# A change to a kernel

A Trainium2 kernel in Tile. Each change is traced through the code before it is run; then its result is given, and at the end why.

## The kernel

This version passes the check below.

~~~python
import math
from contextlib import ExitStack
import numpy as np
import concourse.bass as bass
import concourse.tile as tile
from concourse import mybir
from concourse.masks import make_identity
F32 = mybir.dt.float32
I32 = mybir.dt.int32
AF = mybir.ActivationFunctionType
ALU = mybir.AluOpType
PSUM = bass.MemoryType.PSUM
DRAM = bass.MemoryType.DRAM
S = 128
C = 192
CH = 96
GROUP = 6
NC = 16
L = S // 2 + 1
LO, HI = 19, 109
WIN = HI - LO
DI = 384
NJ = DI // 128
NS = 16
RANK = 12
T = 512
ROWS = 8
PIECE = ROWS * S
NPIECE = S // ROWS
TWO_PI_HI = 6.28125
TWO_PI_MID = 0.0019350051879882812
TWO_PI_LO = 2.0 * math.pi - TWO_PI_HI - TWO_PI_MID
ROUND = 12582912.0
PI_F32 = 3.1415925
def _bc(ap, axis, n):
    a = ap.unsqueeze(axis)
    shape = list(a.shape)
    shape[axis] = n
    return a.to_broadcast(shape)
def _group_stats(nc, small, psum, g_ones, mv, out, eps):
    ps = psum.tile([CH, 512], F32, name="ps")
    nc.tensor.matmul(ps[:, 0:2], g_ones, mv[:, :, 0], start=True, stop=True)
    nc.vector.tensor_scalar(out[:, :, 0], ps[:, 0:2], 1.0 / GROUP, None, ALU.mult)
    d = small.tile([CH, 2], F32, name="gs_d")
    nc.vector.tensor_sub(d, mv[:, :, 0], out[:, :, 0])
    nc.vector.tensor_mul(d, d, d)
    nc.vector.tensor_add(d, d, mv[:, :, 1])
    ps2 = psum.tile([CH, 512], F32, name="ps")
    nc.tensor.matmul(ps2[:, 0:2], g_ones, d, start=True, stop=True)
    v = small.tile([CH, 2], F32, name="gs_v")
    nc.vector.tensor_scalar(v, ps2[:, 0:2], 1.0 / GROUP, eps, ALU.mult, ALU.add)
    nc.scalar.activation(v, v, AF.Sqrt)
    nc.vector.reciprocal(out[:, :, 1], v)
def _polar(nc, pool, re, im, n):
    def tmp():
        return pool.tile([128, NC * L], F32, name="u")[:, 0:n]
    mag, b = tmp(), tmp()
    nc.scalar.activation(mag, re, AF.Square)
    nc.scalar.activation(b, im, AF.Square)
    nc.gpsimd.tensor_add(mag, mag, b)
    nc.scalar.activation(mag, mag, AF.Sqrt)
    ax, ay, big, pha = b, tmp(), tmp(), tmp()
    nc.scalar.activation(ax, re, AF.Abs)
    nc.scalar.activation(ay, im, AF.Abs)
    nc.vector.tensor_tensor(big, ax, ay, ALU.max)
    nc.vector.tensor_scalar(big, big, 1e-37, None, ALU.max)
    nc.vector.tensor_tensor(pha, ax, ay, ALU.min)
    nc.vector.reciprocal(big, big)
    nc.vector.tensor_mul(pha, pha, big)
    nc.vector.tensor_tensor(ax, ay, ax, ALU.is_gt)
    nc.scalar.activation(pha, pha, AF.Arctan)
    nc.vector.tensor_scalar(ay, pha, -1.0, math.pi / 2, ALU.mult, ALU.add)
    nc.vector.copy_predicated(pha, ax.bitcast(I32), ay)
    nc.vector.tensor_scalar(ax, re, 0.0, None, ALU.is_lt)
    nc.vector.tensor_scalar(ay, pha, -1.0, math.pi, ALU.mult, ALU.add)
    nc.vector.copy_predicated(pha, ax.bitcast(I32), ay)
    nc.vector.scalar_tensor_tensor(
        pha.bitcast(I32), im.bitcast(I32), -2147483648, pha.bitcast(I32),
        ALU.bitwise_and, ALU.bitwise_or,
    )
    return mag, pha
def _from_polar(nc, pool, half_pi, mag, pha, n):
    def tmp():
        return pool.tile([128, NC * L], F32, name="u")[:, 0:n]
    k, co = tmp(), tmp()
    nc.vector.tensor_scalar(k, pha, 1.0 / (2.0 * math.pi), ROUND, ALU.mult, ALU.add)
    nc.vector.tensor_scalar(k, k, -ROUND, None, ALU.add)
    for part in (TWO_PI_HI, TWO_PI_MID, TWO_PI_LO):
        nc.vector.scalar_tensor_tensor(pha, k, -part, pha, ALU.mult, ALU.add)
    nc.vector.tensor_scalar(pha, pha, PI_F32, -PI_F32, ALU.min, ALU.max)
    nc.scalar.activation(co, pha, AF.Abs)
    nc.scalar.activation(co, co, AF.Sin, bias=half_pi, scale=-1.0)
    nc.scalar.activation(pha, pha, AF.Sin)
    nc.vector.tensor_mul(pha, pha, mag)
    nc.vector.tensor_mul(mag, co, mag)
    return mag, pha
def layer0(tc, x, xmid, st2, w):
    nc = tc.nc
    B = x.shape[0]
    with ExitStack() as ctx:
        def pool(name, bufs, **kw):
            return ctx.enter_context(tc.tile_pool(name=name, bufs=bufs, **kw))
        cp = pool("l0c", 1)
        dram = pool("l0d", 2, space=DRAM)
        xp = pool("l0x", 5)
        xnp = pool("l0n", 2)
        sp = pool("l0s", 2)
        imp = pool("l0i", 2)
        zp = pool("l0z", 2)
        up = pool("l0u", 10)
        qp = pool("l0q", 1)
        psA = pool("l0p", 4, space=PSUM)
        psB = pool("l0r", 2, space=PSUM)
        def const(name):
            src = w[name]
            t = cp.tile(list(src.shape), F32, name="c_" + name)
            nc.sync.dma_start(out=t, in_=src)
            return t
        g_ones, w1T, w2T, c0T, c0b = (const(k) for k in ("g_ones", "w1T", "w2T", "c0T", "c0b"))
        bd, bdb, rm = const("bd"), const("bdb"), const("rowmask")
        fr_cat, fr_lhs, fi_cat = const("fr_cat"), const("fr_lhs"), const("fi_cat")
        rf_cat, rf_lhs, ri_cat, ri_out = (const(k) for k in ("rf_cat", "rf_lhs", "ri_cat", "ri_out"))
        half_pi = cp.tile([128, 1], F32, name="half_pi")
        nc.vector.memset(half_pi, math.pi / 2)
        magC = cp.tile([128, 18, WIN + 2], F32, name="magC")
        nc.vector.memset(magC, 0.0)
        dmag = []
        zrow = cp.tile([1, S], F32, name="zrow")
        nc.vector.memset(zrow, 0.0)
        for i in range(min(2, B)):
            d = dram.tile([NC * S + 2, S], F32, name=f"dmag{i}", bufs=1)
            nc.sync.dma_start(out=d[0:1, :], in_=zrow)
            nc.sync.dma_start(out=d[NC * S + 1 : NC * S + 2, :], in_=zrow)
            dmag.append(d)
        def split(v):
            return v.rearrange("(t p) f -> p t f", p=CH)
        def load(b, p):
            xt = xp.tile([CH, 2, PIECE], F32, name="xt")
            src = x[b].rearrange("c h w -> c (h w)")[:, p * PIECE : (p + 1) * PIECE]
            nc.sync.dma_start(out=xt, in_=split(src))
            return xt
        def bn(st, p, xt):
            for t in range(2):
                for q in range(PIECE // 512):
                    nc.vector.bn_stats(
                        st[:, t, p * (PIECE // 512) + q, :], xt[:, t, q * 512 : (q + 1) * 512]
                    )
        def bn_done(st, out):
            mv = sp.tile([CH, 2, 2], F32, name="mv")
            for t in range(2):
                nc.vector.bn_aggr(mv[:, t, :], st[:, t, :, :])
            _group_stats(nc, sp, psA, g_ones, mv, out, 1e-5)
        def normalized(xt, gst):
            xn = xnp.tile([CH, 2, PIECE], F32, name="xn")
            for t in range(2):
                nc.vector.tensor_scalar(
                    xn[:, t, :], xt[:, t, :], gst[:, t, 0:1], gst[:, t, 1:2],
                    ALU.subtract, ALU.mult,
                )
            return xn
        def analyse(xT, c0, cat, lhs, nl, g):
            z = zp.tile([128, 2, 4, S], F32, name="z")[:, :, :, 0:nl]
            for q in range(2):
                ps = psA.tile([128, 512], F32, name="ps")
                v = ps[:, 0 : 4 * nl].rearrange("p (c r l) -> p c r l", c=2, r=2)
                for cc in range(2):
                    nc.tensor.matmul(
                        v[:, cc].rearrange("p r l -> p (r l)"), xT[:, c0 + 4 * g + 2 * q + cc, :],
                        cat, start=True, stop=True,
                    )
                nc.scalar.copy(z[:, :, 2 * q : 2 * q + 2, :], v.rearrange("p c r l -> p r c l"))
            out = []
            for first, second in ((0, 2), (1, 0)):
                ps = psA.tile([128, 512], F32, name="ps")
                v = ps[:, 0 : 4 * nl].rearrange("p (c l) -> p c l", c=4)
                nc.tensor.matmul(v, lhs[:, first, :], z[:, 0], start=True, stop=False)
                nc.tensor.matmul(v, lhs[:, second, :], z[:, 1], start=False, stop=True)
                out.append(ps[:, 0 : 4 * nl])
            return out
        def spectrum(xT, c0, cat, lhs, nl, groups):
            n = 4 * nl * len(groups)
            re = up.tile([128, NC * L], F32, name="u")[:, 0:n]
            im = up.tile([128, NC * L], F32, name="u")[:, 0:n]
            for i, g in enumerate(groups):
                pr, pi = analyse(xT, c0, cat, lhs, nl, g)
                at = slice(4 * nl * i, 4 * nl * (i + 1))
                nc.scalar.copy(re[:, at], pr)
                nc.vector.tensor_scalar(im[:, at], pi, 0.0, None, ALU.add)
                yield
            return _polar(nc, up, re, im, n)
        def by_row(d, c0, nch):
            return d[c0 * S : (c0 + nch) * S, :].rearrange("(c k) l -> k c l", k=S)
        def linear(i, rhs, n):
            ps = psA.tile([128, 512], F32, name="ps")
            nc.tensor.matmul(ps[:, 0:n], bd[:, i, :], rhs, start=True, stop=True)
            return ps[:, 0:n]
        def analysis(b, got):
            st = sp.tile([CH, 2, NPIECE * (PIECE // 512), 6], F32, name="st")
            for p in range(NPIECE):
                bn(st, p, load(b, p))
                yield
            gst = sp.tile([CH, 2, 2], F32, name="gst")
            bn_done(st, gst)
            xT = imp.tile([128, 2 * NC, S], F32, name="img")
            for p in range(NPIECE):
                xn = normalized(load(b, p), gst)
                ps = psA.tile([128, 512], F32, name="ps")
                v = ps[:, 0 : ROWS * 2 * NC].rearrange("p (r c) -> p r c", r=ROWS)
                for r in range(ROWS):
                    for t in range(2):
                        nc.tensor.matmul(
                            v[:, r, :], xn[:, t, r * S : (r + 1) * S], w1T[:, t, NC:],
                            start=t == 0, stop=t == 1,
                        )
                nc.any.tensor_copy(
                    xT[:, :, p * ROWS : (p + 1) * ROWS], v.rearrange("p r c -> p c r")
                )
                yield
            got.update(gst=gst, xT=xT)
        def branches(b, got):
            xT = got["xT"]
            dm = dmag[b % len(dmag)]
            dp = dram.tile([NC * S, S], F32, name="dp")
            for half in range(2):
                mag, pha = yield from spectrum(
                    xT, 0, fr_cat, fr_lhs, S, (2 * half, 2 * half + 1)
                )
                for src, dst in ((mag, dm[1 : NC * S + 1, :]), (pha, dp)):
                    nc.sync.dma_start(
                        out=by_row(dst, 8 * half, 8), in_=src.rearrange("k (c l) -> k c l", c=8)
                    )
            dh = [dram.tile([NC * S, L], F32, name=f"dh{i}") for i in range(2)]
            polar = yield from spectrum(xT, NC, rf_cat, rf_lhs, L, range(4))
            for src, dst in zip(polar, dh):
                nc.sync.dma_start(
                    out=by_row(dst, 0, NC), in_=src.rearrange("k (c l) -> k c l", c=NC)
                )
            magQ = qp.tile([128, 18, S], F32, name="magQ")
            nc.sync.dma_start(
                out=magQ[:, 1:17, :], in_=dm[1 : NC * S + 1, :].rearrange("(p r) l -> p r l", r=16)
            )
            nc.sync.dma_start(
                out=magQ[:, 0:1, :], in_=dm[0 : NC * S, :].rearrange("(p r) l -> p r l", r=16)[:, 0:1, :]
            )
            nc.sync.dma_start(
                out=magQ[:, 17:18, :],
                in_=dm[2 : NC * S + 2, :].rearrange("(p r) l -> p r l", r=16)[:, 15:16, :],
            )
            nc.vector.tensor_tensor(
                magC[:, :, 1 : WIN + 1], magQ[:, :, LO:HI], _bc(rm[:, 0, :], 2, WIN), ALU.mult
            )
            nc.vector.tensor_tensor(
                magQ[:, 1:17, LO:HI], magQ[:, 1:17, LO:HI], _bc(rm[:, 1, 1:17], 2, WIN), ALU.mult
            )
            df = [dram.tile([NC * S, S], F32, name=f"df{i}") for i in range(2)]
            dpv = dp.rearrange("(p r) l -> p (r l)", r=16)
            for half in range(2):
                n = 8 * S
                mo = up.tile([128, NC * L], F32, name="u")[:, 0:n]
                po = up.tile([128, NC * L], F32, name="u")[:, 0:n]
                ph = up.tile([128, NC * L], F32, name="u")[:, 0:n]
                nc.sync.dma_start(out=ph, in_=dpv[:, half * n : (half + 1) * n])
                for q in range(2):
                    r0 = 8 * half + 4 * q
                    at = slice(512 * q, 512 * (q + 1))
                    psf = linear(9, magQ[:, 1 + r0 : 5 + r0, :], 512)
                    pss = psA.tile([128, 512], F32, name="ps")
                    v = pss[:, 0 : 4 * WIN].rearrange("p (r l) -> p r l", r=4)
                    for tap in range(9):
                        i, j = divmod(tap, 3)
                        nc.tensor.matmul(
                            v, bd[:, tap, :], magC[:, r0 + i : r0 + i + 4, j : j + WIN],
                            start=tap == 0, stop=tap == 8,
                        )
                    f = zp.tile([128, 4, S], F32, name="f")
                    s = zp.tile([128, 4, WIN], F32, name="s")
                    nc.scalar.activation(
                        f, psf.rearrange("p (r l) -> p r l", r=4), AF.Identity, bias=bdb[:, 1:2]
                    )
                    fc = f[:, :, LO:HI]
                    rows = slice(1 + r0, 5 + r0)
                    nc.vector.tensor_tensor(fc, fc, _bc(rm[:, 1, rows], 2, WIN), ALU.mult)
                    nc.vector.scalar_tensor_tensor(
                        s, v, bdb[:, 0:1], _bc(rm[:, 0, rows], 2, WIN), ALU.add, ALU.mult
                    )
                    nc.vector.tensor_add(fc, fc, s)
                    nc.scalar.activation(
                        mo[:, at], linear(10, f, 512), AF.Identity, bias=bdb[:, 2:3]
                    )
                    nc.scalar.activation(
                        po[:, at], linear(11, ph[:, at], 512), AF.Identity, bias=bdb[:, 3:4]
                    )
                    yield
                for src, dst in zip(_from_polar(nc, up, half_pi, mo, po, n), df):
                    nc.sync.dma_start(
                        out=dst.rearrange("(p r) l -> p (r l)", r=16)[:, half * n : (half + 1) * n],
                        in_=src,
                    )
            n = NC * L
            di = [dram.tile([NC * S, L], F32, name=f"di{i}") for i in range(2)]
            inner = []
            for src in dh:
                t = up.tile([128, NC * L], F32, name="u")
                nc.sync.dma_start(out=t, in_=src.rearrange("(p r) l -> p (r l)", r=16))
                for q in range(4):
                    at = slice(4 * L * q, 4 * L * (q + 1))
                    nc.scalar.activation(
                        t[:, at], linear(12, t[:, at], 4 * L), AF.Identity, bias=bdb[:, 4:5]
                    )
                inner.append(t)
                yield
            for src, dst in zip(_from_polar(nc, up, half_pi, *inner, n), di):
                nc.sync.dma_start(out=dst.rearrange("(p r) l -> p (r l)", r=16), in_=src)
            img = imp.tile([128, 2 * NC, S], F32, name="img")
            for half in range(2):
                fq = [up.tile([128, NC * L], F32, name="u")[:, 0 : 8 * S] for _ in range(2)]
                fq = [t.rearrange("k (c l) -> k c l", c=8) for t in fq]
                for t, src in zip(fq, df):
                    nc.sync.dma_start(out=t, in_=by_row(src, 8 * half, 8))
                for q in range(4):
                    z = zp.tile([128, 2, 2, S], F32, name="zi")
                    ps = psA.tile([128, 512], F32, name="ps")
                    v = ps.rearrange("p (c r l) -> p c r l", c=2, r=2)
                    for cc in range(2):
                        for r in range(2):
                            nc.tensor.matmul(
                                v[:, cc], fq[r][:, 2 * q + cc, :], fi_cat[:, r], start=r == 0, stop=r == 1
                            )
                    nc.scalar.copy(z, v)
                    ps = psA.tile([128, 512], F32, name="ps")
                    v = ps.rearrange("p (c r l) -> p c r l", c=2, r=2)
                    for cc in range(2):
                        for r in range(2):
                            nc.tensor.matmul(
                                v[:, cc], z[:, cc, r, :], fi_cat[:, r], start=r == 0, stop=r == 1
                            )
                    sq = zp.tile([128, 2, 2, S], F32, name="sq")
                    nc.scalar.activation(sq, v, AF.Square)
                    c = 8 * half + 2 * q
                    nc.gpsimd.tensor_add(img[:, c : c + 2, :], sq[:, :, 0, :], sq[:, :, 1, :])
                    yield
            nc.scalar.activation(img[:, 0:NC, :], img[:, 0:NC, :], AF.Sqrt)
            hq = [up.tile([128, NC * L], F32, name="u") for _ in range(2)]
            hq = [t.rearrange("k (c l) -> k c l", c=NC) for t in hq]
            for t, src in zip(hq, di):
                nc.sync.dma_start(out=t, in_=by_row(src, 0, NC))
            for q in range(4):
                po4 = psA.tile([128, 512], F32, name="ps")
                for e in range(2):
                    z = zp.tile([128, 2, 2, S], F32, name="zi")
                    ps = psA.tile([128, 512], F32, name="ps")
                    v = ps.rearrange("p (c r l) -> p c r l", c=2, r=2)
                    for cc in range(2):
                        for r in range(2):
                            nc.tensor.matmul(
                                v[0:L, cc], hq[r][:, 4 * q + 2 * e + cc, :], ri_cat[:, r],
                                start=r == 0, stop=r == 1,
                            )
                    nc.scalar.copy(z[0:L], v[0:L])
                    for cc in range(2):
                        for r in range(2):
                            at = slice((2 * e + cc) * S, (2 * e + cc + 1) * S)
                            nc.tensor.matmul(
                                po4[:, at], z[0:L, cc, r, :], ri_out[:, r, :], start=r == 0, stop=r == 1
                            )
                nc.vector.tensor_copy(
                    img[:, NC + 4 * q : NC + 4 * q + 4, :], po4.rearrange("p (c l) -> p c l", c=4)
                )
                yield
            dimg = dram.tile([2 * NC, S, S], F32, name="dimg")
            nc.sync.dma_start(out=dimg.rearrange("c h w -> h c w"), in_=img)
            got.update(dimg=dimg)
        def synthesis(b, got):
            gst, dimg = got["gst"], got["dimg"]
            st = sp.tile([CH, 2, NPIECE * (PIECE // 512), 6], F32, name="st")
            dflat = dimg.rearrange("c h w -> c (h w)")
            for p in range(NPIECE):
                xt = load(b, p)
                xn = normalized(xt, gst)
                cat = qp.tile([3 * NC, PIECE], F32, name="cat", bufs=2)
                nc.sync.dma_start(out=cat[NC:, :], in_=dflat[:, p * PIECE : (p + 1) * PIECE])
                x0 = qp.tile([NC, PIECE], F32, name="x0", bufs=2)
                for q in range(PIECE // 512):
                    at = slice(q * 512, (q + 1) * 512)
                    ps = psA.tile([128, 512], F32, name="ps")
                    for t in range(2):
                        nc.tensor.matmul(
                            ps[0:NC], w1T[:, t, 0:NC], xn[:, t, at], start=t == 0, stop=t == 1
                        )
                    nc.scalar.copy(x0[:, at], ps[0:NC])
                    ps = psA.tile([128, 512], F32, name="ps")
                    nc.tensor.matmul(ps[0:NC], c0T, x0[:, at], start=True, stop=True)
                    nc.scalar.activation(cat[0:NC, at], ps[0:NC], AF.Identity, bias=c0b)
                    pr = psB.tile([CH, 2, 512], F32, name="pr")
                    for t in range(2):
                        nc.tensor.matmul(
                            pr[:, t, :], w2T[:, t * CH : (t + 1) * CH], cat[:, at], start=True, stop=True
                        )
                    nc.vector.tensor_add(xt[:, :, at], xt[:, :, at], pr)
                bn(st, p, xt)
                nc.gpsimd.dma_start(
                    out=split(xmid[b][:, p * PIECE : (p + 1) * PIECE]), in_=xt
                )
            bn_done(st, st2[:, b])
        got = [{} for _ in range(B)]
        for _ in analysis(0, got[0]):
            pass
        for b in range(B):
            ahead = analysis(b + 1, got[b + 1]) if b + 1 < B else iter(())
            for _ in branches(b, got[b]):
                next(ahead, None)
            for _ in ahead:
                pass
            synthesis(b, got[b])
def layer1(tc, xmid, out, st2, w, n_tok=S * S):
    nc = tc.nc
    B = len(xmid)
    NCHUNK = n_tok // T
    G = 2
    LEAD, LAG = 5, 3
    with ExitStack() as ctx:
        def pool(name, bufs, **kw):
            return ctx.enter_context(tc.tile_pool(name=name, bufs=bufs, **kw))
        cp = pool("l1c", 1)
        dram = pool("l1d", 3, space=DRAM)
        xp = pool("l1x", 3)
        lp = pool("l1l", 1)
        jp = pool("l1j", 4)
        tp = pool("l1t", 2)
        bcp = pool("l1b", NS // G)
        scp = pool("l1s", 4)
        op = pool("l1o", 1)
        ps1 = pool("l1p", 3, space=PSUM)
        psd = pool("l1q", 1, space=PSUM)
        psa = pool("l1a", 3, space=PSUM)
        psy = pool("l1y", 1, space=PSUM)
        def const(name):
            src = w[name]
            t = cp.tile(list(src.shape), F32, name="c_" + name)
            nc.sync.dma_start(out=t, in_=src)
            return t
        wiT, ln_g, ln_b, xpT, dtT, dtb = (const(k) for k in ("wiT", "ln_g", "ln_b", "xpT", "dtT", "dtb"))
        cw, cb, dp, woT, A = (const(k) for k in ("cw", "cb", "dp", "woT", "A_log"))
        ident = cp.tile([128, 128], F32, name="ident")
        make_identity(nc, ident)
        ones = cp.tile([128, CH], F32, name="ones")
        nc.vector.memset(ones, 1.0)
        eps = cp.tile([128, 1], F32, name="eps")
        nc.vector.memset(eps, 1e-5)
        nmr = cp.tile([CH, B, 2], F32, name="nmr")
        nc.vector.scalar_tensor_tensor(
            nmr, st2[:, :, :, 0], -1.0, st2[:, :, :, 1], ALU.mult, ALU.mult
        )
        bxz = cp.tile([128, 2 * NJ], F32, name="bxz")
        ps = ps1.tile([128, 512], F32, name="ps")
        for m in range(2 * NJ):
            for t in range(2):
                nc.tensor.matmul(
                    ps[:, m : m + 1], wiT[:, t, m * 128 : (m + 1) * 128], ln_b[:, t : t + 1],
                    start=t == 0, stop=t == 1,
                )
        nc.vector.tensor_copy(bxz, ps[:, 0 : 2 * NJ])
        for t in range(2):
            nc.vector.tensor_scalar(wiT[:, t, :], wiT[:, t, :], ln_g[:, t : t + 1], None, ALU.mult)
        nc.scalar.activation(A, A, AF.Exp)
        nc.vector.tensor_scalar(A, A, -1.0, None, ALU.mult)
        dcw = cp.tile([128, NJ, 4, 128], F32, name="dcw")
        ddp = cp.tile([128, NJ, 128], F32, name="ddp")
        for j in range(NJ):
            for k in range(4):
                nc.vector.tensor_scalar(dcw[:, j, k, :], ident, cw[:, j, k : k + 1], None, ALU.mult)
            nc.vector.tensor_scalar(ddp[:, j, :], ident, dp[:, j : j + 1], None, ALU.mult)
        halo = cp.tile([128, NJ, 3], F32, name="halo")
        last = {}
        def psum():
            return ps1.tile([128, 512], F32, name="ps")
        total = B * NCHUNK
        NG = NS // G
        NGR = NJ * NG
        got = [{} for _ in range(total)]
        def load_x(i):
            b, ch = divmod(i, NCHUNK)
            xm = xp.tile([CH, 2, T], F32, name="xm")
            nc.sync.dma_start(
                out=xm, in_=xmid[b][:, ch * T : (ch + 1) * T].rearrange("(t p) f -> p t f", p=CH)
            )
            got[i]["xm"] = xm
        def front(i):
            b, ch = divmod(i, NCHUNK)
            g = got[i]
            xm = g["xm"]
            s = lp.tile([CH, 2, T], F32, name="s")
            for t in range(2):
                nc.scalar.activation(
                    s[:, t, :], xm[:, t, :], AF.Identity,
                    bias=nmr[:, b, t : t + 1], scale=st2[:, b, t, 1:2],
                )
            yield
            mu = psum()
            for t in range(2):
                nc.tensor.matmul(mu[0:CH], ones[0:CH, :], s[:, t, :], start=t == 0, stop=t == 1)
            yield
            nc.vector.scalar_tensor_tensor(
                s, _bc(mu[0:CH], 1, 2), -1.0 / C, s, ALU.mult, ALU.add
            )
            yield
            sq = lp.tile([CH, 2, T], F32, name="sq")
            nc.scalar.activation(sq, s, AF.Square)
            yield
            var = psum()
            for q in range(4):
                for t in range(2):
                    nc.tensor.matmul(
                        var[:, q : q + 1], sq[:, t, q * 128 : (q + 1) * 128], ones[0:CH, 0:1],
                        start=t == 0, stop=t == 1,
                    )
            yield
            rs = tp.tile([128, 4], F32, name="rs")
            nc.scalar.activation(rs, var[:, 0:4], AF.Sqrt, bias=eps, scale=1.0 / C)
            yield
            nc.vector.reciprocal(rs, rs)
            dg = lp.tile([128, 4, 128], F32, name="dg")
            nc.vector.tensor_tensor(dg, _bc(ident, 1, 4), _bc(rs, 2, 128), ALU.mult)
            yield
            rb = psum()
            for q in range(4):
                nc.tensor.matmul(
                    rb[0:CH, q * 128 : (q + 1) * 128], ones, dg[:, q, :], start=True, stop=True
                )
            yield
            nc.vector.tensor_tensor(s, s, _bc(rb[0:CH], 1, 2), ALU.mult)
            yield
            def in_proj(m):
                pp = psum()
                for t in range(2):
                    nc.tensor.matmul(
                        pp, wiT[:, t, m * 128 : (m + 1) * 128], s[:, t, :], start=t == 0, stop=t == 1
                    )
                return pp
            xs = lp.tile([128, NJ, T + 3], F32, name="xs")
            if ch == 0:
                nc.gpsimd.memset(xs[:, :, 0:3], 0.0)
            else:
                nc.gpsimd.tensor_copy(xs[:, :, 0:3], halo)
            for j in range(NJ):
                pp = in_proj(j)
                yield
                nc.scalar.activation(xs[:, j, 3:], pp, AF.Identity, bias=bxz[:, j : j + 1])
            nc.gpsimd.tensor_copy(halo, xs[:, :, T : T + 3])
            def conv(j, pc, half):
                for k in (2 * half, 2 * half + 1):
                    nc.tensor.matmul(
                        pc, dcw[:, j, k, :], xs[:, j, k : k + T], start=k == 0, stop=k == 3
                    )
            u = g["u"] = [jp.tile([128, T], F32, name="u", bufs=5) for _ in range(NJ)]
            zs = g["zs"] = [jp.tile([128, T], F32, name="zs", bufs=5) for _ in range(NJ)]
            def silu_u(j, pc):
                nc.scalar.activation(u[j], pc, AF.Silu, bias=cb[:, j : j + 1])
            def silu_z(j, pp):
                nc.scalar.activation(zs[j], pp, AF.Silu, bias=bxz[:, NJ + j : NJ + j + 1])
            z0 = in_proj(NJ)
            yield
            z1 = in_proj(NJ + 1)
            yield
            silu_z(0, z0)
            silu_z(1, z1)
            c = []
            for j in range(NJ):
                if j == 2:
                    silu_u(0, c[0])
                    silu_u(1, c[1])
                c.append(psum())
                conv(j, c[j], 0)
                yield
                conv(j, c[j], 1)
                yield
            z2 = in_proj(NJ + 2)
            yield
            silu_u(2, c[2])
            silu_z(2, z2)
            yield
            px = psum()
            for j in range(NJ):
                nc.tensor.matmul(
                    px[0 : RANK + 2 * NS], xpT[:, j, :], u[j], start=j == 0, stop=j == NJ - 1
                )
            yield
            xd = tp.tile([RANK + 2 * NS, T], F32, name="xd")
            nc.scalar.copy(xd, px[0 : RANK + 2 * NS])
            dbc = g["dbc"] = dram.tile([2, NS, T], F32, name="dbc")
            nc.sync.dma_start(out=dbc.rearrange("a s t -> (a s) t"), in_=xd[RANK:, :])
            yield
            dt = g["dt"] = [jp.tile([128, T], F32, name="dt") for _ in range(NJ)]
            dtu = g["dtu"] = [jp.tile([128, T], F32, name="dtu") for _ in range(NJ)]
            def dt_proj(j):
                pd = psum()
                nc.tensor.matmul(
                    pd, dtT[:, j * 128 : (j + 1) * 128], xd[0:RANK, :], start=True, stop=True
                )
                return pd
            def softplus(j, pd):
                nc.scalar.activation(dt[j], pd, AF.Softplus, bias=dtb[:, j : j + 1])
            d = [dt_proj(0), dt_proj(1)]
            yield
            d.append(dt_proj(2))
            yield
            for j in range(NJ):
                softplus(j, d[j])
            yield
            for j in range(NJ):
                nc.vector.tensor_mul(dtu[j], dt[j], u[j])
        def load_bc(i, sg):
            t = bcp.tile([128, 2, G, T], F32, name="bc")
            nc.sync.dma_start(
                out=t, in_=got[i]["dbc"][:, sg * G : (sg + 1) * G, :].partition_broadcast(128)
            )
            got[i]["bc", sg] = t
        def inputs(n, k):
            g = got[n]
            j, sg = divmod(k, NG)
            if sg == 0:
                g["dp"] = psd.tile([128, T], F32, name="dp")
                nc.scalar.copy(g["dp"], g["dtu"][j])
            db = scp.tile([128, G, T], F32, name="db")
            if 2 * k % 5 < 2:
                nc.gpsimd.tensor_tensor(db, _bc(g["dtu"][j], 1, G), g["bc", sg][:, 0], ALU.mult)
            else:
                nc.vector.tensor_tensor(db, _bc(g["dp"], 1, G), g["bc", sg][:, 0], ALU.mult)
            g["db", k] = db
        states = [(n, k, q) for n in range(total) for k in range(NGR) for q in range(G)]
        das = {}
        def decay(at):
            if at < len(states):
                n, k, q = states[at]
                j, sg = divmod(k, NG)
                st = sg * G + q
                das[at] = psa.tile([128, T], F32, name="da")
                nc.scalar.activation(das[at], got[n]["dt"][j], AF.Exp, scale=A[:, j, st : st + 1])
        def scans(pos, n, k):
            g = got[n]
            j, sg = divmod(k, NG)
            ch = n % NCHUNK
            if k == 0:
                g["carry"] = tp.tile([128, NJ, NS], F32, name="carry")
                g["before"], last["carry"] = last.get("carry"), g["carry"]
            db = g.pop(("db", k))
            h = scp.tile([128, G, T], F32, name="h", bufs=3)
            for q in range(G):
                st = sg * G + q
                nc.vector.tensor_tensor_scan(
                    h[:, q, :], das.pop(G * pos + q), db[:, q, :],
                    0.0 if ch == 0 else g["before"][:, j, st : st + 1], ALU.mult, ALU.add,
                )
                decay(G * pos + q + 3)
            nc.scalar.copy(g["carry"][:, j, sg * G : (sg + 1) * G], h[:, :, T - 1])
            hc = scp.tile([128, G, T], F32, name="hc")
            nc.gpsimd.tensor_tensor(hc, h, g["bc", sg][:, 1], ALU.mult)
            g["hc", k] = hc
        def sums(n, k):
            g = got[n]
            j, sg = divmod(k, NG)
            if sg == 0:
                g["py", j] = psy.tile([128, T], F32, name="py")
            py, hc = g["py", j], g.pop(("hc", k))
            for q in range(G):
                nc.tensor.matmul(py, ident, hc[:, q, :], start=sg == 0 and q == 0, stop=False)
            if sg == NG - 1:
                nc.tensor.matmul(py, ddp[:, j, :], g["u"][j], start=False, stop=True)
        def gate(n, j):
            g = got[n]
            yg = g["yg", j] = op.tile([128, T], F32, name="yg", bufs=3)
            nc.vector.tensor_mul(yg, g["py", j], g["zs"][j])
        def finish(n):
            b, ch = divmod(n, NCHUNK)
            g = got[n]
            o = op.tile([CH, 2, T], F32, name="o")
            for t in range(2):
                po = psum()
                for j in range(NJ):
                    nc.tensor.matmul(
                        po[0:CH], woT[:, j, t * CH : (t + 1) * CH], g["yg", j],
                        start=j == 0, stop=j == NJ - 1,
                    )
                yield
                nc.vector.tensor_add(o[:, t, :], po[0:CH], g["xm"][:, t, :])
            nc.sync.dma_start(
                out=out[b][:, ch * T : (ch + 1) * T].rearrange("(t p) f -> p t f", p=CH), in_=o
            )
            got[n] = None
        order = [(n, k) for n in range(total) for k in range(NGR)]
        with tc.manual_schedule():
            load_x(0)
            if total > 1:
                load_x(1)
            for _ in front(0):
                pass
            for sg in range(NG):
                load_bc(0, sg)
            for pos in range(2):
                inputs(*order[pos])
            for at in range(3):
                decay(at)
            ahead = front(1) if total > 1 else iter(())
            for _ in range(LEAD):
                next(ahead, None)
            tail = iter(())
            for pos, (n, k) in enumerate(order):
                j, sg = divmod(k, NG)
                if k == NGR - LEAD:
                    for _ in ahead:
                        pass
                    ahead = front(n + 2) if n + 2 < total else iter(())
                if k in (4, 5, 6):
                    next(tail, None)
                next(ahead, None)
                if pos + 2 < len(order):
                    inputs(*order[pos + 2])
                if sg == LAG and pos > LAG:
                    m, q = order[pos - LAG - 1]
                    gate(m, q // NG)
                    if q == NGR - 1:
                        tail = finish(m)
                scans(pos, n, k)
                if pos >= LAG:
                    sums(*order[pos - LAG])
                if k == NGR - 10 and n + 2 < total:
                    load_x(n + 2)
                if k >= NGR - LEAD and n + 1 < total:
                    load_bc(n + 1, k - (NGR - LEAD))
                if k < NG - LEAD and n:
                    load_bc(n, k + LEAD)
            for at in order[-LAG:]:
                sums(*at)
            gate(total - 1, NJ - 1)
            for _ in finish(total - 1):
                pass
def _transforms():
    n = S
    def conv(a, k):
        m = a.shape[-1] + k.shape[0] - 1
        return np.fft.ifft(np.fft.fft(a, n=m, axis=-1) * np.fft.fft(k, n=m))
    def fractional(f):
        a = 0.5
        alpha = a * math.pi / 2
        y = np.zeros((len(f), 2 * n - 1), complex)
        y[:, ::2] = f
        fi = conv(y, np.sinc(np.arange(-(2 * n - 3), 2 * n - 2) / 2.0))[:, 2 * n - 3 : 4 * n - 4]
        fi = np.pad(fi, ((0, 0), (n - 1, n - 1)))
        k = np.arange(-2 * n + 2, 2 * n - 1)
        chirp = np.exp(-1j * math.pi / n * math.tan(alpha / 2) / 4 * k**2)
        c = math.pi / n / math.sin(alpha) / 4
        m = np.arange(-(4 * n - 4), 4 * n - 3)
        r = conv(chirp * fi, np.exp(1j * c * m**2))[:, 4 * n - 4 : 8 * n - 7]
        r = chirp * r * math.sqrt(c / math.pi)
        return np.exp(-1j * (1 - a) * math.pi / 4) * r[:, n - 1 : 3 * n - 2 : 2]
    eye = np.eye(n)
    order = (np.arange(n) + n // 2) % n
    back = np.argsort(order)
    centred = (np.fft.ifft(eye[:, order], axis=-1) * math.sqrt(n))[:, back]
    fT = fractional(eye)
    gT = fractional(centred)
    k = np.outer(np.arange(n), np.arange(n)) % n
    co, si = np.cos(2 * np.pi * np.arange(n) / n), np.sin(2 * np.pi * np.arange(n) / n)
    co[[n // 4, 3 * n // 4]] = 0.0
    si[[0, n // 2]] = 0.0
    co, si = co[k], si[k]
    twice = np.full((L, 1), 2.0)
    twice[[0, L - 1]] = 1.0
    def both(re, im):
        return np.stack([np.concatenate([re, im], 1), np.concatenate([-im, re], 1)], 1)
    got = {
        "fr_cat": np.concatenate([fT.real, fT.imag], 1),
        "fr_lhs": np.stack([fT.real, fT.imag, -fT.imag], 1),
        "fi_cat": both(gT.real, gT.imag),
        "rf_cat": np.concatenate([co[:, :L], -si[:, :L]], 1),
        "rf_lhs": np.stack([co, -si, si], 1),
        "ri_cat": both(co / n, si / n),
        "ri_out": np.stack([twice * co[:L] / n, -twice * si[:L] / n], 1),
    }
    rows = np.arange(8)[:, None] * 16 - 1 + np.arange(18)[None]
    inside = ((rows >= LO) & (rows < HI)).astype(np.float32)
    got["rowmask"] = np.tile(np.stack([inside, 1 - inside], 1), (NC, 1, 1))
    c = np.arange(CH) // GROUP
    got["g_ones"] = c[:, None] == c[None]
    return {k: np.ascontiguousarray(v, np.float32) for k, v in got.items()}
def _laid_out(i):
    f = {k.removeprefix("L0_conv_").removeprefix("L1_conv_"): np.asarray(v) for k, v in i.items()}
    def by_half(a):
        return np.swapaxes(a.reshape(2, CH, *a.shape[1:]), 0, 1)
    def by_tile(a):
        return np.swapaxes(a.reshape(NJ, 128, *a.shape[1:]), 0, 1)
    taps = [f["mag_s_w"][:, :, r, c] for r in range(3) for c in range(3)]
    mats = taps + [f["mag_f_w"], f["mag_w"], f["pha_w"], f["conv_1_w"]]
    bd = np.zeros((NC, 8, len(mats), NC, 8), np.float32)
    for m, a in enumerate(mats):
        for blk in range(8):
            bd[:, blk, m, :, blk] = a.T
    biases = [f[k] for k in ("mag_s_b", "mag_f_b", "mag_b", "pha_b", "conv_1_b")]
    got = {
        "x": f["x"],
        "w1T": by_half(f["conv1_w"].T),
        "w2T": f["conv2_w"].T,
        "c0T": f["conv_0_w"].T,
        "c0b": f["conv_0_b"][:, None],
        "bd": bd.reshape(128, len(mats), 128),
        "bdb": np.stack([np.repeat(b, 8) for b in biases], 1),
        "wiT": by_half(f["in_proj_w"].T),
        "ln_g": by_half(f["ln_g"]),
        "ln_b": by_half(f["ln_b"]),
        "xpT": by_tile(f["x_proj_w"].T),
        "dtT": f["dt_proj_w"].T,
        "dtb": by_tile(f["dt_proj_b"]),
        "cw": by_tile(f["conv_w"][:, 0, :]),
        "cb": by_tile(f["conv_b"]),
        "dp": by_tile(f["Dp"]),
        "woT": by_tile(f["out_proj_w"].T),
        "A_log": by_tile(f["A_log"]),
    }
    return {k: np.ascontiguousarray(v) for k, v in got.items()}
def program(tc, x, out, w):
    B = x.shape[0]
    with (
        tc.tile_pool(name="keep", bufs=1) as keep,
        tc.tile_pool(name="mid", bufs=1, space=DRAM) as mid,
    ):
        st2 = keep.tile([CH, B, 2, 2], F32, name="st2")
        xmid = [mid.tile([C, S * S], F32, name=f"xmid{b}") for b in range(B)]
        layer0(tc, x, xmid, st2, w)
        layer1(tc, xmid, [out[b].rearrange("c h w -> c (h w)") for b in range(B)], st2, w)
def kernel(**inputs):
    import concourse.bacc as bacc
    from concourse.bass_utils import run_bass_kernel_spmd
    nc = bacc.Bacc("TRN2", target_bir_lowering=False, num_devices=1)
    arrays, aps = {}, {}
    for name, a in {**_laid_out(inputs), **_transforms()}.items():
        arrays[f"in_{name}"] = a
        aps[name] = nc.dram_tensor(f"in_{name}", a.shape, mybir.dt.from_np(a.dtype), kind="ExternalInput").ap()
    out = nc.dram_tensor("out_0", aps["x"].shape, F32, kind="ExternalOutput").ap()
    with tile.TileContext(nc) as tc:
        program(tc, aps["x"], out, aps)
    r = run_bass_kernel_spmd(nc, [arrays], core_ids=[0])
    return r.results[0]["out_0"]
~~~

## The check

Each version is built for the chip and then run in the instruction-level simulator with its race detector on. The run must end, and the outputs must be finite and agree with the reference within bounds. A version can fail by a data race, a semaphore race, a deadlock, NaN or inf, wrong values, a read of memory that it has not written, or a refusal by the build. The simulator fills memory that was never written with NaN and refuses most reads of bytes that still belong to an earlier tile. Tile gives a tile its slot at its first write; tiles of one tag take their slots in the order in which the code first writes them, while other ready work may be reordered; a deadlock over slots is found when the kernel is built. The race detector takes semaphore waits and drains, with what follows from them, as order. Queue order serves between TensorE's matmuls and transposes, except in the row-tile case below; on another engine it does not order a compute instruction's write after an earlier compute instruction's read, whatever the distance. It also counts as data races, when nothing orders them, two engines on one PSUM bank and 32-partition quadrant, reads included; two matmuls from different row tiles of one tiling mode into one bank and quadrant; and two Pool instructions in which different Q7 cores both read or both write the same 16 partitions, the cores being counted from each operand's start partition. A wait on an engine's compute instruction covers its earlier compute instructions. Most reads of SBUF or PSUM bytes last written under another tensor's name are refused, padding included.

## Change 1, to the kernel above

~~~diff
--- before.py
+++ after.py
@@ -417,7 +417,7 @@
     B = len(xmid)
     NCHUNK = n_tok // T
     G = 2
-    LEAD, LAG = 5, 3
+    LAG, FRONT, BCL = 3, 14, 5
     with ExitStack() as ctx:
         def pool(name, bufs, **kw):
             return ctx.enter_context(tc.tile_pool(name=name, bufs=bufs, **kw))
@@ -515,10 +515,10 @@
                         start=t == 0, stop=t == 1,
                     )
             yield
-            rs = tp.tile([128, 4], F32, name="rs")
-            nc.scalar.activation(rs, var[:, 0:4], AF.Sqrt, bias=eps, scale=1.0 / C)
-            yield
-            nc.vector.reciprocal(rs, rs)
+            nc.scalar.activation(var[:, 4:8], var[:, 0:4], AF.Sqrt, bias=eps, scale=1.0 / C)
+            yield
+            rs = var[:, 8:12]
+            nc.vector.reciprocal(rs, var[:, 4:8])
             dg = lp.tile([128, 4, 128], F32, name="dg")
             nc.vector.tensor_tensor(dg, _bc(ident, 1, 4), _bc(rs, 2, 128), ALU.mult)
             yield
@@ -552,11 +552,12 @@
                     nc.tensor.matmul(
                         pc, dcw[:, j, k, :], xs[:, j, k : k + T], start=k == 0, stop=k == 3
                     )
-            u = g["u"] = [jp.tile([128, T], F32, name="u", bufs=5) for _ in range(NJ)]
-            zs = g["zs"] = [jp.tile([128, T], F32, name="zs", bufs=5) for _ in range(NJ)]
+            u, zs = g["u"], g["zs"] = {}, {}
             def silu_u(j, pc):
+                u[j] = jp.tile([128, T], F32, name="u", bufs=5)
                 nc.scalar.activation(u[j], pc, AF.Silu, bias=cb[:, j : j + 1])
             def silu_z(j, pp):
+                zs[j] = jp.tile([128, T], F32, name="zs", bufs=5)
                 nc.scalar.activation(zs[j], pp, AF.Silu, bias=bxz[:, NJ + j : NJ + j + 1])
             z0 = in_proj(NJ)
             yield
@@ -590,39 +591,40 @@
             dbc = g["dbc"] = dram.tile([2, NS, T], F32, name="dbc")
             nc.sync.dma_start(out=dbc.rearrange("a s t -> (a s) t"), in_=xd[RANK:, :])
             yield
-            dt = g["dt"] = [jp.tile([128, T], F32, name="dt") for _ in range(NJ)]
-            dtu = g["dtu"] = [jp.tile([128, T], F32, name="dtu") for _ in range(NJ)]
+            dt, dtu = g["dt"], g["dtu"] = {}, {}
             def dt_proj(j):
                 pd = psum()
                 nc.tensor.matmul(
                     pd, dtT[:, j * 128 : (j + 1) * 128], xd[0:RANK, :], start=True, stop=True
                 )
                 return pd
-            def softplus(j, pd):
-                nc.scalar.activation(dt[j], pd, AF.Softplus, bias=dtb[:, j : j + 1])
             d = [dt_proj(0), dt_proj(1)]
             yield
             d.append(dt_proj(2))
             yield
             for j in range(NJ):
-                softplus(j, d[j])
+                dt[j] = jp.tile([128, T], F32, name="dt")
+                nc.scalar.activation(dt[j], d[j], AF.Softplus, bias=dtb[:, j : j + 1])
+            yield
             yield
             for j in range(NJ):
-                nc.vector.tensor_mul(dtu[j], dt[j], u[j])
+                dtu[j] = jp.tile([128, T], F32, name="dtu")
+                nc.gpsimd.tensor_tensor(dtu[j], dt[j], u[j], ALU.mult)
         def load_bc(i, sg):
             t = bcp.tile([128, 2, G, T], F32, name="bc")
             nc.sync.dma_start(
                 out=t, in_=got[i]["dbc"][:, sg * G : (sg + 1) * G, :].partition_broadcast(128)
             )
             got[i]["bc", sg] = t
+        def dtu_copy(n, j):
+            g = got[n]
+            g["dp"] = psd.tile([128, T], F32, name="dp")
+            nc.scalar.copy(g["dp"], g["dtu"][j])
         def inputs(n, k):
             g = got[n]
             j, sg = divmod(k, NG)
-            if sg == 0:
-                g["dp"] = psd.tile([128, T], F32, name="dp")
-                nc.scalar.copy(g["dp"], g["dtu"][j])
             db = scp.tile([128, G, T], F32, name="db")
-            if 2 * k % 5 < 2:
+            if sg in (2, 6, 7):
                 nc.gpsimd.tensor_tensor(db, _bc(g["dtu"][j], 1, G), g["bc", sg][:, 0], ALU.mult)
             else:
                 nc.vector.tensor_tensor(db, _bc(g["dp"], 1, G), g["bc", sg][:, 0], ALU.mult)
@@ -660,16 +662,33 @@
             g = got[n]
             j, sg = divmod(k, NG)
             if sg == 0:
-                g["py", j] = psy.tile([128, T], F32, name="py")
+                g["py", j] = psy.tile([128, T // 128, 128], F32, name="py")
             py, hc = g["py", j], g.pop(("hc", k))
             for q in range(G):
-                nc.tensor.matmul(py, ident, hc[:, q, :], start=sg == 0 and q == 0, stop=False)
-            if sg == NG - 1:
-                nc.tensor.matmul(py, ddp[:, j, :], g["u"][j], start=False, stop=True)
+                for blk in range(T // 128):
+                    first = sg == 0 and q == 0 and blk == 0
+                    nc.tensor.matmul(
+                        py[:, blk, :], hc[:, q, blk * 128 : (blk + 1) * 128], ident, start=first,
+                        stop=sg == NG - 1 and q == G - 1 and blk == T // 128 - 1,
+                        is_transpose=True, skip_group_check=True,
+                    )
+        def evacuate(n, j):
+            g = got[n]
+            yt = g["yt", j] = op.tile([128, T // 128, 128], F32, name="yt")
+            nc.scalar.copy(yt, g["py", j])
+        def turn(n, j):
+            g = got[n]
+            pf = g["pf", j] = psum()
+            nc.tensor.matmul(pf, ddp[:, j, :], g["u"][j], start=True, stop=False)
+            for blk in range(T // 128):
+                nc.tensor.matmul(
+                    pf[:, blk * 128 : (blk + 1) * 128], g["yt", j][:, blk, :], ident, start=False,
+                    stop=blk == T // 128 - 1, is_transpose=True, skip_group_check=True,
+                )
         def gate(n, j):
             g = got[n]
             yg = g["yg", j] = op.tile([128, T], F32, name="yg", bufs=3)
-            nc.vector.tensor_mul(yg, g["py", j], g["zs"][j])
+            nc.vector.tensor_mul(yg, g["pf", j], g["zs"][j])
         def finish(n):
             b, ch = divmod(n, NCHUNK)
             g = got[n]
@@ -688,49 +707,68 @@
             )
             got[n] = None
         order = [(n, k) for n in range(total) for k in range(NGR)]
+        fronts = []
+        def start_front(n):
+            if n < total:
+                fronts.append(front(n))
+        def step_fronts():
+            for f in list(fronts):
+                if next(f, f) is f:
+                    fronts.remove(f)
         with tc.manual_schedule():
-            load_x(0)
-            if total > 1:
-                load_x(1)
+            for i in range(min(2, total)):
+                load_x(i)
             for _ in front(0):
                 pass
             for sg in range(NG):
                 load_bc(0, sg)
+            dtu_copy(0, 0)
             for pos in range(2):
                 inputs(*order[pos])
             for at in range(3):
                 decay(at)
-            ahead = front(1) if total > 1 else iter(())
-            for _ in range(LEAD):
-                next(ahead, None)
+            start_front(1)
+            for _ in range(NGR - FRONT):
+                step_fronts()
             tail = iter(())
             for pos, (n, k) in enumerate(order):
                 j, sg = divmod(k, NG)
-                if k == NGR - LEAD:
-                    for _ in ahead:
-                        pass
-                    ahead = front(n + 2) if n + 2 < total else iter(())
-                if k in (4, 5, 6):
+                if k == FRONT:
+                    start_front(n + 2)
+                if k == NGR - 4 and n + 1 < total:
+                    assert len(fronts) == (n + 2 < total), fronts
+                if k in (6, 7, 8):
                     next(tail, None)
-                next(ahead, None)
-                if pos + 2 < len(order):
-                    inputs(*order[pos + 2])
-                if sg == LAG and pos > LAG:
-                    m, q = order[pos - LAG - 1]
+                if pos >= LAG:
+                    sums(*order[pos - LAG])
+                if sg == NG - 4 and pos + 4 < len(order):
+                    m, q = order[pos + 4]
+                    dtu_copy(m, q // NG)
+                if sg == 4 and pos >= NG:
+                    m, q = order[pos - 5]
+                    turn(m, q // NG)
+                if sg == 5 and pos >= NG:
+                    m, q = order[pos - 5 - 1]
                     gate(m, q // NG)
                     if q == NGR - 1:
                         tail = finish(m)
+                step_fronts()
+                if pos + 2 < len(order):
+                    inputs(*order[pos + 2])
                 scans(pos, n, k)
-                if pos >= LAG:
-                    sums(*order[pos - LAG])
-                if k == NGR - 10 and n + 2 < total:
+                if sg == 2 and pos >= NG:
+                    m, q = order[pos - 3]
+                    evacuate(m, q // NG)
+                if k == FRONT - 5 and n + 2 < total:
                     load_x(n + 2)
-                if k >= NGR - LEAD and n + 1 < total:
-                    load_bc(n + 1, k - (NGR - LEAD))
-                if k < NG - LEAD and n:
-                    load_bc(n, k + LEAD)
+                if k >= NGR - BCL and n + 1 < total:
+                    load_bc(n + 1, k - (NGR - BCL))
+                if k < NG - BCL and n:
+                    load_bc(n, k + BCL)
             for at in order[-LAG:]:
                 sums(*at)
+            evacuate(total - 1, NJ - 1)
+            turn(total - 1, NJ - 1)
             gate(total - 1, NJ - 1)
             for _ in finish(total - 1):
                 pass
~~~

### Trace

1. Hunks in order.
 - `LEAD, LAG` become `LAG, FRONT, BCL = 3, 14, 5`.
 - `rs` leaves `tp` and becomes columns 4:8 and 8:12 of the PSUM tile `var`.
 - `u` and `zs` (`jp`, `bufs=5` each) become dicts, with tiles made inside `silu_u`/`silu_z`.
 - `dt`, `dtu` (4 slots each) are made lazily. One yield is added, and the `dtu` product moves to GpSimd.
 - `dtu_copy` is split out of `inputs`, and the GpSimd choice becomes `sg in (2, 6, 7)`.
 - `sums` uses fp32 transposes into `py`. `evacuate` copies to `yt` (`op`, 1 slot). `turn` transposes into `pf` (`ps`, 3 slots) with the `ddp` matmul. `gate` reads `pf`.
 - The main loop is rearranged, with a list `fronts`.

2. `var` hunk. ScalarE reads `var[:, 0:4]` and writes `var[:, 4:8]`. VectorE reads 4:8 and writes 8:12, then `dg` takes `ident` (SBUF) and `rs` (PSUM). All are fp32, and each VectorE instruction has one PSUM tensor input, which the Trainium skill's PSUM page allows. Columns 4:8 and 8:12 are written before they are read, and Tile orders same-bank pairs within a tensor. Closed.

3. Space, in bytes per partition, rounded to 32.
 - Constants: 6144+544+1536+2304+192+512+384+6144+1536 = 19296, plus ten small ones, about 384 for small B: 19680.
 - `xp` 12288; `lp` 4096+4096+2048+6208 = 16448; `jp` 10240+10240+8192+8192 = 36864.
 - `tp` 4096+384 = 4480; `bcp` 65536; `scp` 16384+12288+16384 = 45056; `op` 4096+6144+2048 = 12288.
 - `st2` about 32. The total is 212672, against about 208 KiB. It fits narrowly for small B; B is not printed.
 PSUM banks: 3+1+3+1 = 8. Closed.

4. Front length. The yields are: s 1, mu 2, centre 3, sq 4, var 5, sqrt 6, dg 7, rb 8, scale 9, in_proj 10-12, z0 13, z1 14, conv 15-20, z2 21, silu pair 22, px 23, dbc 24, dt_proj 25-26, softplus 27, blank 28. The 29th `next` does `dtu` and ends. With NGR = 24, front(1) gets 24-14 = 10 steps before the loop. A later front gets steps 1-10 at k = 14..23. Either way step m ≥ 11 falls at k = m-11 of chunk n, for front(n+1). It ends at k = 18, so at k = 20 only front(n+2) remains and the assert holds.

5. `dp`. `dtu_copy` runs at sg 4 for the next j. The old `dp` is last read by `inputs` for sg 5, issued at sg 3; sg 6 and 7 read `dtu`. At k = 20 the copy needs `dtu[0]` of n+1, which was written at k = 18. Closed.

6. `bc`. `load_bc(n+1, 0)` is at k = 19, after `dbc` (step 24, k = 13) and after the slot's last reader, `scans` k = 16. The sg 5 load at k = 0 follows the read at k = 23 of the old chunk. Closed.

7. `dt`, `dtu`, four slots each. `dt` of n+1 is written at k = 16 (step 27). `dt[1]` of n had its last decay, state 31, issued in scans 14. Only `dt[2]` is live, so three slots are available. `dtu` at k = 18 is similar. Closed.

8. Transposes. `hc` is the stationary operand and `ident` the moving one, so `py[:, blk, :]` receives the transposed block. The single start clears the bank's bits; blocks 1-3 overwrite on first touch and the rest add. The skill's never-accumulates warning is for 1- and 2-byte elements, and an fp32 transpose sets the bits. It does not state outright that an fp32 transpose adds, so a doubt about values remains. `turn` starts the bank with a full-width `ddp` matmul and then adds blocks. `py` is evacuated at sg 2 before the next `sums` with sg 0 at sg 3, so its one slot is ordered.

9. `u` slots. Does `u[2]` of n+1 find a slot? `u[0]`, `u[1]` of chunk 1 are written at step 19, k = 8, and fill slots 4 and 5 beside the three of chunk 0. `u[2]` comes at step 22, k = 11. The first `u` of chunk 0 is still to be read by `nc.tensor.matmul(pf, ddp[:, j, :], g["u"][j], ...)`, called when `sg == 4 and pos >= NG` with `order[pos - 5]`: pos 12, giving k = 7, j = 0. So at pos 11 ScalarE waits for a PE read that comes later in the code. Is that alone a cycle? At pos 12 `turn` precedes `step_fronts`, `yt` was copied at pos 10, and `ps` holds only c2 and z2, so the PE can reach it. This wait alone could resolve if PE work is allowed to go on.

10. `zs` slots. `zs[0]`, `zs[1]` of chunk 1 come at step 15, k = 4, filling slots 4 and 5. `silu_z(2, z2)` comes at step 22, pos 11, and needs slot six of five. The oldest, `zs[0]` of chunk 0, is read only by `gate`, under `if sg == 5 and pos >= NG:` with `order[pos - 5 - 1]`: pos 13, order[7], j = 0. So `silu_z2` on ScalarE waits for the VectorE `gate` of pos 13.

11. What stands before that gate on VectorE? The scans of pos 11 and 12. `scans(12)` needs decays for states 24 and 25. `decay(G * pos + q + 3)` issues state 24 at pos 10, q = 1, and state 25 at pos 11, q = 0. `scans` follows `step_fronts` in pos 11, so decay 25 is an ScalarE Exp behind `silu_z2`. The loop closes:
 - `silu_z2` waits for gate(0,0);
 - gate(0,0) is behind scans(12) on VectorE;
 - scans(12) waits for da 25;
 - da 25 is behind `silu_z2` on ScalarE.
 Both queues are strict FIFO by the Trainium skill's TensorE page, and the order is written under `tc.manual_schedule()`.

12. Could an earlier release break it? The old code gated j = 0 at pos 11 and reached step 22 at k = 16, so it had a free slot. Here the front is five positions earlier and the gate two later, while `bufs=5` stays. For n ≥ 1 there is a further miss: at k = 4 four `zs` are live (three of n, plus `zs[2]` of n-1 until k = 5), yet two new ones are written. Only moving decays ahead of the blocked Silu would undo step 11, and the manual order gives no sign of that.

13. Weighing. The slot cycle of steps 10-11 occurs in the first chunk (total ≥ 32) and is met at build, before any value exists. The fp32 accumulating transpose comes after it. The forecast is a deadlock over the `zs` slots, with `u` short as well.

Verdict before the run: it deadlocks (chance of passing: 11 in 100).

### Result

The version deadlocked.

~~~text
DeadlockException: Deadlock detected!
Tile zs_7495 (needed by I-7496, InstActivation from kernel.py::561) is waiting for a slot of tag 'zs' (without tag= or offset=, a tile's tag is its name) of pool 'l1j' (bufs=5); all of that tag's slots are held by zs_7121, zs_7123, zs_7149, zs_7322, zs_7324.
If the tiles on a line above must be live at the same time, raise bufs= for their tag or give some of them another tag.
  line 877, in kernel: with tile.TileContext(nc) as tc:
~~~

## Trying a fix

Steps 10 to 12 found this. `zs_7495` at line 561 is `zs[2]` of chunk 1. `zs_7121`, `zs_7123`, `zs_7149` are chunk 0's and `zs_7322`, `zs_7324` chunk 1's, filling `bufs=5`. The front must run two positions later, but end by k = 19.

~~~diff
--- before.py
+++ after.py
@@ -418,5 +418,5 @@
     NCHUNK = n_tok // T
     G = 2
-    LAG, FRONT, BCL = 3, 14, 5
+    LAG, FRONT, BCL = 3, 16, 5
     with ExitStack() as ctx:
         def pool(name, bufs, **kw):
@@ -606,5 +606,4 @@
                 dt[j] = jp.tile([128, T], F32, name="dt")
                 nc.scalar.activation(dt[j], d[j], AF.Softplus, bias=dtb[:, j : j + 1])
-            yield
             yield
             for j in range(NJ):
~~~

Step m now falls at k = m - 9. The first two `zs` come at k = 6, after the gate at k = 5; `zs[2]` and `u[2]` come at k = 13, after `turn` at 12 and `gate` at 13. `dtu` is written at k = 19, before `dtu_copy` and the assert at 20. At k = 17 `mu` needs a fourth `ps` slot, but `softplus` at 18 can free one. The accumulating fp32 transposes remain the main risk. Chance of passing: 76 in 100.

The patched version stopped with an error in the simulator.

~~~text
RuntimeError: Attempt to read from psum tensor ps_7512 but that data is in the middle of an accumulation group. 
~~~

### A second try, on top of the first

The slot fault is gone: the build now ends, and a fault that it hid shows. The message names a `ps` tensor, read inside an open accumulation group. It gives no line; the likely tile is `pf`. In `turn` the `ddp` matmul covers all 512 columns with `start=True, stop=False`, without `skip_group_check`. The four transposes carry `skip_group_check=True`; only the last has a stop. So the group opened by `ddp` is closed by nothing, since the transposes skip the tracking, and `gate` reads all of `pf`. The `py` tile, whose matmuls all skip the tracking, is copied earlier and raised nothing, which fits. The repair can close the group where it was opened: `stop=True` on `ddp`. By the Trainium skill's PSUM page, `last_mm` leaves the written-bits set, so later writes without start still add.

~~~diff
--- before.py
+++ after.py
@@ -679,5 +679,5 @@
             g = got[n]
             pf = g["pf", j] = psum()
-            nc.tensor.matmul(pf, ddp[:, j, :], g["u"][j], start=True, stop=False)
+            nc.tensor.matmul(pf, ddp[:, j, :], g["u"][j], start=True, stop=True)
             for blk in range(T // 128):
                 nc.tensor.matmul(
~~~

The only full-width group on `pf` now opens and closes in one matmul, so `gate` finds none open. The transposes stay after it in TensorE queue order and before the product in `gate`, which still depends on them as writers of the same tile. Slots and space are unchanged. What remains is whether an fp32 transpose without start adds to set columns, in `py` and in `pf`; if it overwrites, the values are wrong. That weighs most. Chance of passing: 77 in 100.

The patched version passed the check.

The run confirms both edits in the simulator: the slots suffice, no read meets an open group, and the transposes add correctly. It settles nothing about the chip. The shift cures the deadlock and keeps the change. The second edit only quiets the simulator's check: a stop changes neither the data nor the written-bits, so the instructions compute the same sums with it as without it, and `gate` was already ordered after the transposes. As it was the only line that differed, the pass shows that the refused read was of `pf`. The first try's "must run two positions later" is too strong: a sixth `zs` slot, given space for it, or an earlier gate would serve. That `py` "raised nothing" was inferred; the message shows one read.

## Why change 1 failed

One of a tag's slots has to be freed by work that does not stand behind the blocked write. Here the blocked write stands on ScalarE and the gate on VectorE, and `tc.manual_schedule()` keeps the written order on both. In the first kernel `bufs=5` held, because the gate at pos 11 came before the Silu at k = 16.

The simulator also refuses a read of PSUM columns whose group, opened by a checked matmul, has had no stop. The first kernel's last full-width `ddp` matmul on `py` had `stop=True`.

On a chip. The build stops while the instructions are being ordered, so no program exists and nothing reaches a chip.

The trace in hindsight. The forecast of a deadlock over `zs` was right. Steps 10 and 11 decided it, and the five holders printed match step 10's count.

Step 12's "Only moving decays ahead of the blocked Silu would undo step 11" is false. Placing the gate before scans(12) on VectorE would also open the circle, as its inputs come from `turn` at pos 12 and `zs`. The patched version opens it by moving the Silu to k = 13.

Step 12's later shortage at k = 4 was not run. By the code it is a wait rather than a second circle: the gate at k = 5 stands behind scans(4), whose last decay, state 9 of that chunk, is issued at k = 3.

Step 13's "with `u` short as well" goes further than step 9 if it is read as a second deadlock. `silu_u(2, c[2])` stands before `silu_z(2, z2)`, yet the message names only `zs`, so `u[2]` had found its slot.

Step 6's "the read at k = 23" is not the sg 5 slot's: its last read is at k = 21.

Step 8 followed the starts of `pf` and not the stops, and so missed the open group. Its doubt whether an fp32 transpose adds is settled for the simulator by the pass of the patched version, not for the chip.

To carry over. When a software pipeline starts one stage earlier and frees its tiles later, recount each tag's live tiles at every first write, then check whether the instruction that frees the first of them stands behind work queued after the blocked write. Where matmuls share a PSUM tile, follow the stops as well as the starts.
